# A change to a kernel

A Trainium2 kernel in raw Bass. Each change is traced through the code before it is run; then its result is given, and at the end why.

## The inputs

From the reference program:

~~~python
kernel_name = 'mk_gnn_ffn_d2_gnn_r16_5592f5'
~~~

The reference program's inputs, by name, type and shape:

~~~text
x: float32 [3125, 256]
src: int32 [103125]
dst: int32 [103125]
L0_gnn_W: float32 [4, 64, 256]
L0_gnn_att: float32 [4, 128]
L0_ffn_sW1: float32 [256, 256]
L0_ffn_sb1: float32 [256]
L0_ffn_sW2: float32 [256, 128]
L0_ffn_sb2: float32 [128]
L0_ffn_sW3: float32 [128, 256]
L0_ffn_sb3: float32 [256]
L0_ffn_eW1: float32 [4, 256, 128]
L0_ffn_eb1: float32 [4, 128]
L0_ffn_eW2: float32 [4, 128, 64]
L0_ffn_eb2: float32 [4, 64]
L0_ffn_eW3: float32 [4, 64, 256]
L0_ffn_eb3: float32 [4, 256]
L0_ffn_gW: float32 [256, 4]
L0_ffn_gb: float32 [4]
L1_gnn_W1: float32 [256, 256]
L1_gnn_b1: float32 [256]
L1_gnn_W2: float32 [256, 256]
L1_gnn_b2: float32 [256]
L1_gnn_a: float32 [1]
L1_ffn_attention_mask: float32 [8, 1, 1, 256]
L1_ffn_wr: float32 [256, 1]
L1_ffn_br: float32 [1]
L1_ffn_w1: float32 [256, 1024]
L1_ffn_b1: float32 [1024]
L1_ffn_w2: float32 [1024, 256]
L1_ffn_b2: float32 [256]
~~~

## The kernel

This version passes the check below. Parts that the changes do not touch are left out, as marked.

~~~python
import concourse.bass as bass
from concourse import mybir
from contextlib import ExitStack, contextmanager
import itertools
FP32 = mybir.dt.float32
BF16 = mybir.dt.bfloat16
FP32R = mybir.dt.float32r
I32 = mybir.dt.int32
ALU = mybir.AluOpType
ACT = mybir.ActivationFunctionType
AXX = mybir.AxisListType.X
N = 3125
# ... lines 13 to 15 left out
F = 256
KF = F // 128
HEADS = 4
# ... lines 19 to 24 left out
WIN = 256
# ... lines 26 to 35 left out
QB = U * P
# ... lines 37 to 110 left out
def normalize_batch(v, X, H, MV, rstd, i, hready, t_ready, dve, first):
    for u in range(U):
# ... lines 113 to 115 left out
        v.tensor_scalar(H[:, u, :], X[:, bass.ds(t, 1), :].rearrange("p a f -> p (a f)"),
                        MV[:, bass.ds(t, 1), 0:1].rearrange("p a b -> p (a b)"),
                        rstd[:, bass.ds(t, 1)], ALU.subtract, ALU.mult).then_inc(hready, 1)
# ... lines 119 to 146 left out
def edges_and_projection_phase(k):
# ... lines 148 to 152 left out
    with scope(nc, k) as (sb, pb, sem):
# ... lines 154 to 205 left out
        lo = sb("lo", [P, U, WIN], BF16)
# ... lines 207 to 227 left out
        with nc.Block() as block:
# ... lines 229 to 288 left out
            def _(dve):
# ... lines 290 to 297 left out
                def normalize(i):
# ... lines 299 to 301 left out
                    for t in range(i * U, (i + 1) * U):
                        v.tensor_scalar(X[:, t, :], X[:, t, :], mv[:, t, 0:1], rstd[:, t:t + 1], ALU.subtract, ALU.mult).then_inc(h_ready, 1)
# ... lines 304 to 345 left out
                cut_keys(nc, v, low, win, rel, rq_i, rq_f, rq, lo)
                v.nop().then_inc(cut_ready, 1)
                v.tensor_scalar(short[:, :], thr[:, 1, :], float(N), None, ALU.mult)
                v.tensor_tensor(out=more[:, :], in0=base2[:, 1, :], in1=base2[:, 0, :], op=ALU.subtract)
# ... lines 350 to 447 left out
            def _(pe):
# ... lines 449 to 495 left out
                transpose_cuts(t_, k, rq, lo, ps_q, ps_l).then_inc(cut_psum, 1)
# ... lines 497 to 506 left out
def cut_keys(nc, v, low, win, rel, rq_i, rq_f, rq, lo):
# ... lines 508 to 515 left out
    v.scalar_tensor_tensor(out=lo[:, :, :], in0=rq_f[:, :, :], scalar=-float(P), in1=rel[:, :, :], op0=ALU.mult, op1=ALU.add)
    v.tensor_scalar(rq[:, :, :], rq_f[:, :, :], -1.0, float(P), ALU.max, ALU.min)
    v.drain()
def transpose_cuts(t_, k, rq, lo, ps_q, ps_l):
    for j in range(U):
        for c in range(2):
            n = 2 * j + c
            for cut, ps in ((rq, ps_q), (lo, ps_l)):
# ... lines 524 to 573 left out
def count_phase(k):
    nc = k.nc
    v, a, t_ = nc.vector, nc.scalar, nc.tensor
    with scope(nc, k) as (sb, pb, sem):
# ... lines 578 to 580 left out
        blk = [k.blk, k.kinds_mem[:, 0:T * QB].rearrange("p (t d) -> p t d", t=T)]
# ... lines 582 to 601 left out
        with nc.Block() as block:
# ... lines 603 to 608 left out
            def _(dve):
                top_b = k.top[:, :].unsqueeze(1).to_broadcast([P, T, HEADS])
                v.tensor_tensor(out=src_exp[:, :, :, 0], in0=k.es[:, :, :], in1=top_b, op=ALU.subtract)
# ... lines 612 to 619 left out
                v.tensor_tensor(out=k.dst_exp[:, :, :, 0], in0=u_dst[:, :, :], in1=m_dst[:, :, :], op=ALU.subtract)
                v.tensor_tensor(out=k.dst_exp[:, :, :, 1], in0=k.dst_exp[:, :, :, 1], in1=m_dst[:, :, :], op=ALU.subtract)
# ... lines 622 to 648 left out
                for m in range(EARLY):
# ... lines 650 to 652 left out
                    lower_kinds(k, m).then_inc(k.kinds_done, GROUPS[m][1])
                v.drain()
            @block.scalar
            def _(act):
# ... lines 657 to 661 left out
                def hist_out(j, w, u):
                    act.wait_ge(hist_done, U * (U * j + w) + u + 1)
                    for b, groups in enumerate(HB):
                        n = len(groups) * G
                        last = a.activation(
                            blk[j % 2][:, :, bass.ds(w * P + u * G * U + groups[0] * G, n)],
# ... lines 668 to 738 left out
            def _(sp):
# ... lines 740 to 744 left out
                for j in range(U - 1):
                    sp.wait_ge(blk_done, U * U * (j + 1) + U)
                    sp.wait_ge(blk_stored, 32 * j + 64)
                    for lo_, hi_ in SPLIT:
                        sp.dma_start(k.counts[:, j * QB:(j + 1) * QB].rearrange("(t p) d -> p t d", p=P)[lo_:hi_],
                                     blk[j % 2][lo_:hi_, :, :]).then_inc(blk_stored, 16)
# ... lines 751 to 759 left out
def more_windows_phase(k, r):
    nc = k.nc
    v, t_, g = nc.vector, nc.tensor, nc.gpsimd
    with scope(nc) as (sb, pb, sem):
# ... lines 764 to 769 left out
        rq, lo = (k.kinds_mem[:, (8 + c) * keys:(9 + c) * keys].rearrange("p (u w) -> p u w", u=U) for c in range(2))
# ... lines 771 to 773 left out
        with nc.Block() as block:
# ... lines 775 to 785 left out
            def _(dve):
# ... lines 787 to 792 left out
                cut_keys(nc, v, low, win, rel, rq_i, rq_f, rq, lo)
# ... lines 794 to 799 left out
            def _(pe):
                pe.wait_ge(cut_ready, 1)
                transpose_cuts(t_, k, rq, lo, ps_q, ps_l).then_inc(cut_psum, 1)
def store_last_block(k, sp):
    for lo_, hi_ in SPLIT:
        sp.dma_start(k.counts[:, (U - 1) * QB:N].rearrange("(t p) d -> p t d", p=P)[lo_:hi_],
                     k.blk[lo_:hi_, :, :]).then_inc(k.blk_stored, 16)
# ... lines 807 to 831 left out
def more_counts_phase(k):
    nc = k.nc
    v, t_ = nc.vector, nc.tensor
    with scope(nc) as (sb, pb, sem):
# ... lines 836 to 843 left out
        with nc.Block() as block:
# ... lines 845 to 856 left out
            def _(dve):
                with dve.Fori(0, T) as i:
# ... lines 859 to 876 left out
                    v.tensor_tensor(out=low[:, :, :], in0=acc[:, :, :], in1=high[:, :, :], op=ALU.subtract)
# ... lines 878 to 948 left out
def gat_attend_phase(k, name, planes):
# ... lines 950 to 955 left out
    with scope(nc) as (sb, pb, sem):
# ... lines 957 to 977 left out
        with nc.Block() as block:
# ... lines 979 to 994 left out
            def _(dve):
# ... lines 996 to 1005 left out
                v.tensor_tensor(out=rows[:, 0, :, :].rearrange("p h t -> p t h"), in0=k.ed[:, :, :], in1=ec[:, :, :], op=ALU.subtract)
                v.scalar_tensor_tensor(out=rows[:, 1, :, :].rearrange("p h t -> p t h"), in0=k.ed[:, :, :], scalar=0.01,
                                       in1=ec[:, :, :], op0=ALU.mult, op1=ALU.subtract)
# ... lines 1009 to 1066 left out
                with act.Fori(1, HEADS) as h:
                    head(h, False)
                head_sums(HEADS - 1)
            @block.tensor
            def _(pe):
                pe.wait_ge(rows_ready, 1)
                for j in range(2):
                    t_.transpose(ps[0:HEADS * T, j, 0:P], rows[:, j, :, :].rearrange("p h t -> p (h t)"), k.ident[0:P, 0:P])
                t_.drain().then_inc(rows_psum, 1)
                def back(h, r):
                    pe.wait_ge(head_out, NC * (h + 1) + NC)
                    if r > 0:
                        pe.wait_ge(back_out, NR * h + r)
                    for s in range(min(7, T - 7 * r)):
                        t = 7 * r + s
                        last = t_.transpose(ps_t[0:P, s * D1:(s + 1) * D1], sums[:, t * P:(t + 1) * P], k.ident[0:D1, 0:D1])
                    last.then_inc(back_psum, 1)
                def head(h, first):
                    for t in range(TT):
                        pe.wait_ge(w_done, TT * h + t + 1)
                        if first and t == 0:
                            pe.wait_ge(rowsT_ready, 1)
                        for c in range(NC):
                            n = min(512, N - 512 * c)
                            if t == 0:
                                pe.wait_ge(head_out, NC * h + c + 1)
                            last = t_.matmul(ps[0:D1, c, 0:n], zt[:, t % RC, :], e1[:, t % R1, 512 * c:512 * c + n],
                                             start=(t == 0), stop=(t == TT - 1))
                        last.then_inc(pv_done, 1)
                        if not first and t >= 2 and t % 2 == 0 and (t - 2) // 2 < NR:
                            back(h - 1, (t - 2) // 2)
                head(0, True)
                with pe.Fori(1, HEADS) as h:
                    head(h, False)
                for r in range(NR):
                    back(HEADS - 1, r)
def gat_finish_phase(k):
    nc = k.nc
    v = nc.vector
    with scope(nc) as (sb, pb, sem):
        den = sb("den", [P, HEADS, T], FP32)
        st = sb("fin_bn_st", [P, U, 6], FP32)
        mv = sb("fin_bn_mv", [P, U, 2], FP32)
        x_in = sem("x_in_again")
        with nc.Block() as block:
            @block.sync
            def _(sp):
                sp.dma_start(k.X[:, :, :], k.x.rearrange("(t p) f -> p t f", p=P)).then_inc(x_in, 16)
            @block.vector
            def _(dve):
                v.tensor_scalar(den[:, :, :], k.acc[:, :, :, DH], 1e-16, None, ALU.max)
                v.drain()
                v.reciprocal(den[:, :, :], den[:, :, :])
                v.drain()
                for h in range(HEADS):
                    v.tensor_tensor(out=k.acc[:, h, :, 0:DH], in0=k.acc[:, h, :, 0:DH],
                                    in1=den[:, h, :].unsqueeze(2).to_broadcast([P, T, DH]), op=ALU.mult)
                v.drain()
                dve.wait_ge(x_in, 16)
                for h in range(HEADS):
                    v.tensor_tensor(out=k.X[:, :, h * DH:(h + 1) * DH], in0=k.X[:, :, h * DH:(h + 1) * DH],
                                    in1=k.acc[:, h, :, 0:DH], op=ALU.add)
                v.drain()
                layernorm_stats(nc, dve, v, k.X, st, mv, k.MV)
                v.memset(k.num[:, :, :, :], 0.0)
                v.drain()
GROUPS = ((0, 4), (4, 4), (8, 4), (12, 4), (16, 4), (20, 5))
RING = 3
SLOTS = 13
KINDS = SLOTS * 2 * QB + 4 * U * W3 + 10
EARLY = 2
def slots_of(m):
    first = 4 * (m % RING)
    return first, first + GROUPS[m][1]
def kinds_of(k):
    return k.kinds_mem[:, 0:SLOTS * 2 * QB].rearrange("p (s e d) -> p s e d", s=SLOTS, e=2)
def mask_tile(k, h, t, slot):
    return k.nc.scalar.activation(kinds_of(k)[:, slot, 0, :], k.ed_b[:, h, :], ACT.Relu, scale=MASK_SCALE, bias=k.es_mask[:, t, h:h + 1])
def upper_kinds(k, m):
    t0, n = GROUPS[m]
# ... lines 1147 to 1157 stand in the diff
    v.drain()
    v.reciprocal(k.den[:, :, :, :], k.den[:, :, :, :])
    v.drain()
    v.tensor_tensor(out=k.num[:, :, :, 0:DH], in0=k.num[:, :, :, 0:DH], in1=k.den[:, :, :, :].to_broadcast([P, HEADS, U, DH]), op=ALU.mult)
    v.drain()
def add_heads(v, k, block):
    x = k.X[:, bass.ds(U * block, U), :].rearrange("p u (h d) -> p h u d", h=HEADS)
    v.tensor_tensor(out=x, in0=x, in1=k.num[:, :, :, 0:DH], op=ALU.add)
    v.drain()
def gat_separable_phase(k):
    nc = k.nc
    v, a, t_ = nc.vector, nc.scalar, nc.tensor
    NM = len(GROUPS)
    BANK = ((0, 1, 2, 3, 4), (5, 6, 7, 3, 4))
# ... lines 1172 to 1178 stand in the diff
        cnt, ed_b = k.blk, k.ed_b
        kinds = kinds_of(k)
        sums_at = SLOTS * QB
        slope, both = (k.kinds_mem[:, :].bitcast(FP32)[:, sums_at + c * U * W3:sums_at + (c + 1) * U * W3].rearrange("p (u w) -> p u w", u=U)
                       for c in range(2))
        num, den = k.num, k.den
        st = sb("set_bn_st", [P, U, 6], FP32)
        mv = sb("set_bn_mv", [P, U, 2], FP32)
        minus = k.iota_mem[0:P, 0:WN * HEADS * WQ].rearrange("p (w h c) -> p w h c", w=WN, h=HEADS)
        ps = pb("ps_sets", [128, 8, 512], FP32)
        x_in = sem("x_in_again")
        cnt_in = [sem(f"cnt_in{m}") for m in range(NM)]
        ed_in = [sem(f"ed_in{h}") for h in range(HEADS)]
        mask_done, kinds_done, group_done = k.mask_done, k.kinds_done, sem("group_done")
        bank_done, slope_done, bank_free = sem("bank_done"), sem("slope_done"), sem("bank_free")
        act_passed, staged_out = sem("act_passed"), sem("staged_out")
        def data(b):
            return (b + U - 1) % U
        def free_slot(n):
            s = n % ST_SLOTS
            return k.cut_mem[:, s * ST_ROWS:(s + 1) * ST_ROWS]
        with nc.Block() as block:
            @block.gpsimd
            def _(pool):
                clear_past(k, pool)
            @block.sync
            def _(sp):
                sp.sem_inc(group_done, NM - 1)
                sp.sem_inc(bank_free, 2 * U)
                def load_ed(j, h):
                    for lo_, hi_ in SPLIT:
                        sp.dma_start(ed_b[lo_:hi_, h, :],
                                     k.ed_dram[h, bass.ds(j * U, U), :].rearrange("(a t) p -> a (t p)", a=1).to_broadcast([hi_ - lo_, QB]))\
                            .then_inc(ed_in[h], 16)
                def load_cnt(j, m):
                    t0, n = GROUPS[m]
                    for lo_, hi_ in SPLIT:
                        sp.dma_start(cnt[lo_:hi_, t0:t0 + n, :],
                                     k.counts.rearrange("(t p) d -> p t d", p=P)[lo_:hi_, t0:t0 + n, bass.ds(j * QB, QB)]).then_inc(cnt_in[m], 16)
                def stage(some):
                    for n in some:
                        if n < ST_ATT:
                            fetch_transposed(k, sp, n, free_slot(n))
                        if n >= ST_COUNT + ST_LAG:
                            store_transposed(k, sp, n - ST_LAG, free_slot(n - ST_LAG))
                wait_staged(k, sp, ST_COUNT)
                sp.sem_inc(staged_out, 1)
                sp.wait_ge(mask_done, T)
                sp.wait_ge(k.blk_stored, 32 * U + 32)
                store_last_block(k, sp)
                sp.wait_ge(mask_done, 2 * T)
                for lo_, hi_ in SPLIT:
                    sp.dma_start(k.X[lo_:hi_, :, :], k.x.rearrange("(t p) f -> p t f", p=P)[lo_:hi_]).then_inc(x_in, 16)
                sp.wait_ge(k.blk_stored, 32 * U + 64)
                for b in range(1, U):
                    for h in range(HEADS - 1):
                        sp.wait_ge(mask_done, T * (HEADS * (b - 1) + h + 1))
                        load_ed(b - 1, h)
                        if b > 1:
                            at = ST_COUNT + ST_HEAD * ((HEADS - 1) * (b - 2) + h)
                            stage(range(at, at + ST_HEAD))
                    for m in range(NM):
                        if m == NM - 2:
                            sp.wait_ge(mask_done, T * HEADS * b)
                            load_ed(b - 1, HEADS - 1)
                        sp.wait_ge(kinds_done, T * (HEADS * b - 1) + sum(GROUPS[m]))
                        load_cnt(b - 1, m)
                stage(range(ST_ATT, ST_ATT + ST_LAG))
            @block.scalar
            def _(act):
                def scaled(b, h, some):
                    q = HEADS * b + h
                    for u in some:
                        pos = ORDER.index(u)
                        act.wait_ge(bank_free, U * q + U + pos + 1)
                        act.sem_inc(act_passed, 1)
                        act.wait_ge(bank_done, U * q + pos + 1)
                        act.sem_inc(act_passed, 1)
                        a.activation(slope[:, u, :], ps[0:P, BANK[h % 2][u], WP:WP + W3], ACT.Copy,
                                     scale=k.dst_exp[:, bass.ds(U * data(b) + u, 1), h, 1:2].rearrange("p a e -> p (a e)")).then_inc(slope_done, 1)
                def masks(b, h, m, part, first):
                    t0, n = GROUPS[m]
                    if first and h == 0 and m < EARLY:
                        return
                    if first and h == 0 and m == NM - 1:
                        act.wait_ge(staged_out, 1)
                        act.sem_inc(act_passed, 1)
                    if m == 0 and part[0] == 0 and not first:
                        act.wait_ge(ed_in[h], 32 * b)
                        act.sem_inc(act_passed, 1)
                    if part[0] == 0 and m == RING - 1:
                        if not (first and h == 0):
                            act.wait_ge(bank_done, U * (HEADS * b + h))
                            act.sem_inc(act_passed, 1)
                    elif part[0] == 0:
                        act.wait_ge(group_done, (NM - 1) * (HEADS * b + h) + (m + RING + 1 if m < RING else m - RING + NM))
                        act.sem_inc(act_passed, 1)
                    for s in range(*part):
                        mask_tile(k, h, t0 + s, slots_of(m)[0] + s).then_inc(mask_done, 1)
                def block_masks(b, first):
                    for h in range(HEADS):
                        before = None if first and h == 0 else (b, h - 1) if h else (b - 1, HEADS - 1)
                        for m in range(NM):
                            n = GROUPS[m][1]
                            if m == 1 and before:
                                masks(b, h, m, (0, 2), first)
                                scaled(*before, SHARED)
                                masks(b, h, m, (2, n), first)
                                scaled(*before, OWN)
                            else:
                                masks(b, h, m, (0, n), first)
                block_masks(0, True)
                with act.Fori(1, U) as b:
                    block_masks(b, False)
                scaled(U - 1, HEADS - 1, ORDER)
            @block.vector
            def _(dve):
                def make_kinds(b, h, m):
                    q = HEADS * b + h
                    t0, n = GROUPS[m]
                    if h == 0 and not isinstance(b, int):
# ... lines 1300 to 1310 stand in the diff
                        dve.wait_ge(slope_done, U * q + ORDER.index(u) + 1)
                        if h == 0:
                            v.tensor_copy(k.dst_sums[:, bass.ds(U * data(b) + u, 1), :].rearrange("p a e -> p (a e)"),
                                          ps[0:P, BANK[0][u], 0:2 * WP].rearrange("p (e c) -> p e c", e=2)[:, :, W3:WP].rearrange("p e a -> p (e a)"))
                        v.scalar_tensor_tensor(out=both[:, u, :], in0=ps[0:P, BANK[h % 2][u], 0:W3],
                                               scalar=k.dst_exp[:, bass.ds(U * data(b) + u, 1), h, 0:1].rearrange("p a e -> p (a e)"),
                                               in1=slope[:, u, :], op0=ALU.mult, op1=ALU.add).then_inc(bank_free, 1)
                def add_parts(h):
                    v.tensor_tensor(out=num[:, h, :, :], in0=both[:, :, 0:D1], in1=both[:, :, D1:2 * D1], op=ALU.add)
                    v.drain()
                    v.tensor_tensor(out=num[:, h, :, :], in0=num[:, h, :, :], in1=both[:, :, 2 * D1:W3], op=ALU.add)
                    v.drain()
                def block_kinds(b, first):
                    for h in range(HEADS):
                        before = None if first and h == 0 else (b, h - 1) if h else (b - 1, HEADS - 1)
                        for m in range(NM):
                            if before:
                                if m == 1:
                                    add_full(*before, SHARED)
                                if m == 2:
                                    add_full(*before, OWN)
                                if m == 3:
                                    v.drain()
                                    add_parts((h - 1) % HEADS)
                            if not first:
                                if m == 4 and h == 0:
                                    head_shares(v, k)
                                if m == 5 and h == 0:
                                    add_heads(v, k, data(b - 1))
                                if m == 4 and h == 1:
                                    batch_stats(v, k.X, st, mv, k.MV, data(b - 1))
                            if not (first and h == 0 and m < EARLY):
                                make_kinds(b, h, m)
                v.tensor_scalar(minus[:, :, :, 0:W3], zrows(k)[:, W0:W0 + WN, :, 1, 0:W3], -1.0, None, ALU.mult)
                v.memset(minus[:, :, 0, W3:WP], -1.0)
                v.drain()
                block_kinds(0, True)
                dve.wait_ge(x_in, 32)
                with dve.Fori(1, U) as b:
                    block_kinds(b, False)
                add_full(U - 1, HEADS - 1, ORDER)
                v.drain()
                add_parts(HEADS - 1)
            @block.tensor
            def _(pe):
                parts = zrows(k)
                for j in range(U):
                    for h in range(HEADS):
                        q = HEADS * j + h
                        for m, (t0, n) in enumerate(GROUPS):
                            pe.wait_ge(kinds_done, T * q + t0 + n)
                            turns = [OWN, SHARED] if m == 0 else [SHARED, OWN] if m == NM - 1 else [range(U)]
                            for some in turns:
                                for s in range(n):
                                    t = t0 + s
                                    for u in some:
                                        if t == 0:
                                            pe.wait_ge(bank_free, U * q + ORDER.index(u) + 1 + (U if u in SHARED else 0))
                                        width = WP if h == 0 else W3
                                        z = [parts[:, t, h, e, 0:width] for e in range(2)]
# ... lines 1371 to 1377 stand in the diff
                                            last = t_.matmul(out[1], kind[1], z[1], start=False, stop=(t == T - 1))
                                        if t == T - 1:
                                            last.then_inc(bank_done, 1)
                            if m < NM - 1:
                                last.then_inc(group_done, 1)
HALF = (QB + 1) // 2
HALVES = [(0, HALF), (HALF, QB - HALF)]
def column(ap):
    return ap.rearrange("(p a) -> p a", a=1)
def moe_phase(k):
    nc = k.nc
    v, a, t_ = nc.vector, nc.scalar, nc.tensor
    X, wr = k.X, k.args
    EX, H2 = 4, 64
    NB1 = 6
    PAIRS = EX // 2
    KNOWN = (slice(0, LAST_DATA * U), slice((LAST_DATA + 1) * U, T))
    FO = 2 * (1 + NB1 + PAIRS + 1)
    E1 = EX + 1
    GR = 4 * E1
    with scope(nc, k) as (sb, pb, sem):
        H = sb("h_moe", [P, U, F], FP32)
        HT = sb("hT_moe", [128, KF, QB], FP32)
        st = sb("bn_st_m", [P, U, 6], FP32)
        mv = sb("bn_mv_m", [P, U, 2], FP32)
        MV = k.MV
        std = sb("std_m", [P, T], FP32)
        rstd = sb("rstd_m", [P, T], FP32)
        eps = sb("eps_m", [P, 1], FP32)
        warm = sb("warm_m", [P, 1], FP32)
        w1 = sb("moe_w1", [128, KF, NB1, 128], FP32)
        w2p = sb("moe_w2p", [128, EX, 128], FP32)
        w2s = sb("moe_w2s", [128, KF, 128], FP32)
        w3p = sb("moe_w3p", [128, PAIRS, F], FP32)
        w3s = sb("moe_w3s", [128, F], FP32)
        b3 = sb("moe_b3", [GR, F], FP32)
        b3_hi = sb("moe_b3_hi", [GR, F], FP32)
        b3_lo = sb("moe_b3_lo", [GR, F], FP32)
        b3_parts = sb("moe_b3_parts", [GR, F], FP32R)
        is_hi = sb("moe_is_hi", [GR, 1], FP32)
        is_lo = sb("moe_is_lo", [GR, 1], FP32)
        b1 = sb("moe_b1", [128, NB1], FP32)
        b2p = sb("moe_b2p", [128, PAIRS], FP32)
        b2s = sb("moe_b2s", [128, 1], FP32)
        gw = sb("gate_w", [128, KF, EX], FP32)
        gb = sb("gate_b", [EX, 1], FP32)
        pick_hi = sb("moe_pick_hi", [GR, PAIRS, 128], FP32)
        pick_lo = sb("moe_pick_lo", [GR, PAIRS, 128], FP32)
        pick = sb("moe_pick", [GR, PAIRS, 128], FP32R)
        A1 = sb("moe_a1", [128, NB1, QB], FP32)
        A2p = sb("moe_a2p", [128, PAIRS, QB], FP32)
        A2s = sb("moe_a2s", [128, QB], FP32)
        lgT = sb("gate_logitsT", [EX, QB], FP32)
        lg = sb("gate_logits", [P, U, EX], FP32)
        ge = sb("gate_exp", [P, U, EX], FP32)
        m1 = sb("gate_m1", [P, U, EX], FP32)
        m2 = sb("gate_m2", [P, U, EX], FP32)
        prio = sb("gate_prio", [P, U, EX], FP32)
        g1 = sb("gate_s1", [P, U], FP32)
        g2 = sb("gate_s2", [P, U], FP32)
        g3 = sb("gate_s3", [P, U], FP32)
        g5 = sb("gate_weights", [P, U, GR], FP32)
        g5_parts = g5[:, :, :].rearrange("p u (a b e) -> p u a b e", a=2, b=2)
        gT = sb("gate_weightsT", [GR, QB], FP32R)
        ps_t = pb("ps_tm", [128, 3, 512], FP32)
        ps_f = pb("ps_fm", [128, 2, 512], FP32)
        ps_o = pb("ps_om", [128, 3, 512], FP32)
        line = sb("m_line", [P, U, F], FP32)
        top = sb("m_top_bits", [P, U, F], FP32)
        half = sb("m_half", [P, U], FP32)
        root_i = sb("m_root_i", [P, U], I32)
        root = sb("m_root", [P, U], FP32)
        square = sb("m_square", [P, U], FP32)
        top_split, hi_out = sem("m_top_split"), sem("m_hi_out")
        bias2_in, shared_in = sem("m_bias2_in"), sem("m_shared_in")
        cleared, first_in, bias_in, w_in = sem("m_cleared"), sem("m_first_in"), sem("m_bias_in"), sem("m_w_in")
        b3_in, b3_top, b3_split = sem("m_b3_in"), sem("m_b3_top"), sem("m_b3_split")
        picks_done, stats_done, std_done = sem("m_picks"), sem("m_stats"), sem("m_std")
        h_ready, t_ready, ht_ready = sem("m_h_ready"), sem("m_t_ready"), sem("m_ht_ready")
        f_done, f_out, share_psum, share_out = sem("m_f_done"), sem("m_f_out"), sem("m_share_psum"), sem("m_share_out")
# ... lines 1458 to 1463 left out
        with nc.Block() as block:
# ... lines 1465 to 1498 left out
            def _(pool):
# ... lines 1500 to 1522 left out
                g.tensor_tensor(out=b3_lo[:, :], in0=b3[:, :], in1=b3_hi[:, :], op=ALU.subtract)
# ... lines 1524 to 1531 left out
            def _(dve):
# ... lines 1533 to 1557 left out
                def gates(i):
# ... lines 1559 to 1562 left out
                    v.tensor_tensor(out=lg[:, :, :], in0=logits, in1=bc(g1), op=ALU.subtract)
# ... lines 1564 to 1576 left out
                    v.tensor_tensor(out=g3[:, :], in0=g1[:, :], in1=g3[:, :], op=ALU.subtract)
# ... lines 1578 to 1593 left out
                    for r in range(2):
                        v.tensor_tensor(out=g5_parts[:, :, r, 1, 0:EX], in0=lg[:, :, :], in1=g5_parts[:, :, r, 0, 0:EX], op=ALU.subtract)
                    v.drain().then_inc(g_ready, 1)
                def gated(i):
                    for c in range(PAIRS):
                        for j, (lo, n) in enumerate(HALVES):
                            dve.wait_ge(f_out, FO * i + 2 + 2 * (1 + NB1 + c) + j + 1)
                            dve.wait_ge(share_psum, 2 * PAIRS * i + 2 * c + j + 1)
                            v.tensor_tensor(out=A2p[:, c, lo:lo + n], in0=ps_t[:, j, 0:n], in1=A2p[:, c, lo:lo + n], op=ALU.mult)
# ... lines 1603 to 1628 left out
                def lines(i):
                    for u in range(U):
                        t = i * U + u
                        v.tensor_scalar(line[:, u, :], row_of(X, t), MV[:, bass.ds(t, 1), 0:1].rearrange("p a b -> p (a b)"),
                                        k.rstd[:, bass.ds(t, 1)], ALU.subtract, ALU.mult)
# ... lines 1634 to 1637 left out
                    v.tensor_tensor(out=k.pa[:, bass.ds(i * U, U), 0:F], in0=line[:, :, :], in1=top[:, :, :], op=ALU.subtract)
# ... lines 1639 to 1666 left out
            def _(act):
# ... lines 1668 to 1678 left out
                def layers(i, lines):
                    m = 0
                    for lo, n in HALVES:
                        act.wait_ge(f_done, FO * i + m + 1)
                        a.activation(lgT[:, lo:lo + n], ps_f[0:EX, m % 2, 0:n], ACT.Identity, bias=gb[:, 0:1]).then_inc(f_out, 1)
                        m += 1
                    for o in range(NB1):
                        for lo, n in HALVES:
                            act.wait_ge(f_done, FO * i + m + 1)
                            a.activation(A1[:, o, lo:lo + n], ps_f[:, m % 2, 0:n], ACT.Relu, bias=b1[:, o:o + 1]).then_inc(f_out, 1)
# ... lines 1689 to 1703 left out
                    for c in range(PAIRS):
                        for lo, n in HALVES:
                            act.wait_ge(f_done, FO * i + m + 1)
                            a.activation(A2p[:, c, lo:lo + n], ps_f[:, m % 2, 0:n], ACT.Relu, bias=b2p[:, c:c + 1]).then_inc(f_out, 1)
                            m += 1
                    for lo, n in HALVES:
                        act.wait_ge(f_done, FO * i + m + 1)
                        a.activation(A2s[:, lo:lo + n], ps_f[:, m % 2, 0:n], ACT.Relu, bias=b2s[:, 0:1]).then_inc(f_out, 1)
# ... lines 1712 to 1733 left out
            def _(pe):
# ... lines 1735 to 1744 left out
                def layers(i, first=False):
# ... lines 1746 to 1749 left out
                    for lo, n in HALVES:
                        free(m)
                        for q in range(KF):
                            last = t_.matmul(ps_f[0:EX, m % 2, 0:n], gw[:, q, :], HT[:, q, lo:lo + n], start=(q == 0), stop=(q == KF - 1))
                        last.then_inc(f_done, 1)
                        m += 1
                    for o in range(NB1):
                        if first and o == EX:
                            pe.wait_ge(shared_in, 16 * KF)
                        for lo, n in HALVES:
                            free(m)
                            for q in range(KF):
                                last = t_.matmul(ps_f[:, m % 2, 0:n], w1[:, q, o, :], HT[:, q, lo:lo + n], start=(q == 0), stop=(q == KF - 1))
# ... lines 1763 to 1774 left out
                    for c in range(PAIRS):
                        for j, (lo, n) in enumerate(HALVES):
                            free(m)
                            for e in (2 * c, 2 * c + 1):
                                last = t_.matmul(ps_f[:, j, 0:n], w2p[:, e, :], A1[:, e, lo:lo + n], start=(e % 2 == 0), stop=(e % 2 == 1))
# ... lines 1780 to 1785 left out
                        for j, (lo, n) in enumerate(HALVES):
# ... lines 1787 to 1789 left out
                            t_.matmul(ps_t[:, j, 0:even], pick[:, c, :], gT[:, lo:lo + even], start=True, stop=True).then_inc(share_psum, 1)
                    for j, (lo, n) in enumerate(HALVES):
                        free(m)
                        for q in range(KF):
                            last = t_.matmul(ps_f[:, j, 0:n], w2s[:, q, :], A1[:, EX + q, lo:lo + n], start=(q == 0), stop=(q == KF - 1))
# ... lines 1795 to 1825 left out
def row_dots(v, k, i, junk, some=range(U)):
# ... lines 1827 to 1829 left out
    for u in some:
        t = i * U + u
        v.scalar_tensor_tensor(out=junk[:, u, :], in0=k.X[:, t, :], scalar=k.stat[:, t, 0:1], in1=k.wr_b[:, :],
                               op0=ALU.subtract, op1=ALU.mult, accum_out=k.dot[:, t:t + 1])
# ... lines 1834 to 1843 left out
def rest_rows(v, k, i, rest):
    for u in range(U):
        t = i * U + u
        v.tensor_scalar(rest[:, u, :], k.X[:, t, :], k.stat[:, t, 0:1], k.stat[:, t, 1:2], ALU.subtract, ALU.mult)
# ... lines 1848 to 1869 left out
class Choice:
    def __init__(self, sb, sem, name, tiles, take, groups, memory=None):
# ... lines 1872 to 1896 left out
        self.hi = sb(name + "hi", [P, tiles], FP32)
        self.lo = sb(name + "lo", [P, 2 * self.pairs], BF16)
# ... lines 1899 to 1905 left out
def choice_start(v, s):
    v.memset(s.run[:, 0:1], 0.0)
    if s.T % 2:
        v.memset(s.lo[:, s.T:2 * s.pairs], -1.0)
# ... lines 1910 to 1939 left out
def choice_places(dve, v, k, s, pos, ids, memory_free=lambda: None):
# ... lines 1941 to 1957 left out
    v.tensor_copy(s.hi[:, :], s.hi_i[:, :])
    v.drain()
    v.scalar_tensor_tensor(out=s.lo[:, 0:s.T], in0=s.hi[:, :], scalar=-float(P), in1=pos[:, :], op0=ALU.mult, op1=ALU.add)
    memory_free()
    v.tensor_tensor(out=s.hot_hi[:, :, :], in0=k.tile_no[:, 0:s.NT].unsqueeze(1).to_broadcast([P, s.T, s.NT]),
                    in1=s.hi[:, :].unsqueeze(2).to_broadcast([P, s.T, s.NT]), op=ALU.is_equal)
# ... lines 1964 to 1966 left out
    lo_pairs = s.lo[:, :].rearrange("p (a c) -> p a c", c=2)
# ... lines 1968 to 1992 left out
def convolutions_phase(k, name, counts, countsT, later):
# ... lines 1994 to 2011 left out
    with scope(nc, later) as (sb, pb, sem):
# ... lines 2013 to 2052 left out
        with nc.Block() as block:
# ... lines 2054 to 2219 left out
            def _(dve):
# ... lines 2221 to 2228 left out
                def split(n, i):
                    v.tensor_scalar(tmp[:, :, :].bitcast(I32), full[:, :, :].bitcast(I32), HI_MASK, None, ALU.bitwise_and)
                    v.drain().then_inc(top_done, 1)
                    v.tensor_tensor(out=ROWS[(n + 1) % 2][:, bass.ds(i * U, U), 0:F], in0=full[:, :, :], in1=tmp[:, :, :],
                                    op=ALU.subtract).then_inc(lo_done, 1)
# ... lines 2234 to 2270 left out
                def means_out(n, i, some=range(U)):
                    q = U * n + i
                    for kk in some:
# ... lines 2274 to 2283 left out
                        hi, lo = ps[0:P, kk, F:2 * F], ps[0:P, kk, 0:F]
# ... lines 2285 to 2288 left out
                        v.scalar_tensor_tensor(out=first[:, kk, :], in0=lo, scalar=share, in1=rows, op0=ALU.mult, op1=ALU.add)
                        v.drain()
                        v.scalar_tensor_tensor(out=(k.last_rows if end else full)[:, kk, :], in0=hi, scalar=share, in1=first[:, kk, :],
# ... lines 2292 to 2300 left out
                def layernorm(out, i):
                    for u in range(U):
                        t = i * U + u
                        v.tensor_scalar(out[:, u, :], row_of(X, t), k.MV[:, bass.ds(t, 1), 0:1].rearrange("p a b -> p (a b)"),
                                        rstd[:, bass.ds(t, 1)], ALU.subtract, ALU.mult)
# ... lines 2306 to 2393 left out
            def _(act):
# ... lines 2395 to 2400 left out
                def hi(n, i):
# ... lines 2402 to 2423 left out
                for n in range(3):
                    if n == 0:
                        widen(0, 0, {U - 1: last_root, 2 * U + 2: lambda: hi(-1, U - 1)})
                    else:
                        widen(n, 0, {3 * U + 2: lambda: hi(n - 1, U - 1)})
                    with act.Fori(1, U) as i:
                        widen(n, i, {3 * U + 2: lambda: hi(n, i - 1)})
                widen(3, 0, {3 * U + 2: lambda: hi(2, U - 1)})
# ... lines 2432 to 2445 left out
def ffn_phase(k):
# ... lines 2447 to 2451 left out
    GROUP = ((0, 3), (3, NTS - 3), (NTS, 3), (NTS + 3, NT - NTS - 3))
# ... lines 2453 to 2457 left out
    def cols(g):
        t0, n = GROUP[g]
        return sum(ROWS[t0:t0 + n])
    def banks(g):
        t0, n = GROUP[g]
        return [list(range(s, min(s + 2, n))) for s in range(0, n, 2)]
    BANKN = [len(banks(g)) for g in range(NGR)]
    with scope(nc) as (sb, pb, sem):
# ... lines 2466 to 2502 left out
        with nc.Block() as block:
# ... lines 2504 to 2519 left out
            def _(pool):
# ... lines 2521 to 2527 left out
                for g in range(EARLY_GROUPS, NGR):
                    t0, n = GROUP[g]
                    for c in range(t0, t0 + n):
# ... lines 2531 to 2538 left out
            def _(dve):
                def normalize(g):
                    t0, n = GROUP[g]
                    dve.wait_ge(rows_in[g], 16 * n)
                    for c in range(t0, t0 + n):
                        x = rows(c)
                        v.tensor_scalar(H[0:ROWS[c], c, :], x[:, 0:F], x[:, F:F + 1], x[:, F + 1:F + 2], ALU.subtract, ALU.mult).then_inc(h_ready, 1)
                    v.drain()
                def add_rows(g):
                    t0, n = GROUP[g]
                    for c in range(t0, t0 + n):
# ... lines 2550 to 2552 left out
                def last_weights():
# ... lines 2554 to 2558 left out
                    for u in range(U):
                        t = L * U + u
                        v.scalar_tensor_tensor(out=junk[:, u, :], in0=X[:, t, :], scalar=k.stat[:, t, 0:1], in1=k.wr_b[:, :],
                                               op0=ALU.subtract, op1=ALU.mult, accum_out=k.dot[:, t:t + 1])
# ... lines 2563 to 2579 left out
                def results(g):
                    t0, n = GROUP[g]
                    for b, tiles in enumerate(banks(g)):
                        dve.wait_ge(o_done, sum(BANKN[0:g]) + b + 1)
                        for i, u in enumerate(tiles):
                            c = t0 + u
# ... lines 2586 to 2588 left out
                        for u in tiles:
                            c = t0 + u
# ... lines 2591 to 2632 left out
            def _(act):
                a.activation(warm[:, :], k.eps[:, :], ACT.Gelu_apprx_tanh)
                def copies(g):
                    t0, n = GROUP[g]
                    for b, tiles in enumerate(banks(g)):
                        act.wait_ge(t_ready, sum(BANKN[0:g]) + b + 1)
                        for i, u in enumerate(tiles):
                            m = ROWS[t0 + u]
# ... lines 2641 to 2656 left out
            def _(pe):
                def transposes(g):
                    t0, n = GROUP[g]
                    for b, tiles in enumerate(banks(g)):
                        if g:
                            pe.wait_ge(ht_ready, sum(BANKN[0:g]))
                        for i, u in enumerate(tiles):
                            c = t0 + u
# ... lines 2665 to 2683 left out
                def results(g, after={}):
                    t0, n = GROUP[g]
                    pe.wait_ge(f_out, HB8 * (g + 1))
                    for b, tiles in enumerate(banks(g)):
                        if g > 1:
                            pe.wait_ge(o_free, sum(BANKN[0:g - 2]) + min(b + 1, BANKN[g - 2]))
                        for i, u in enumerate(tiles):
                            m = ROWS[t0 + u]
# ... lines 2692 to 2717 left out
    for engine in (nc.sync, nc.gpsimd, nc.vector, nc.scalar, nc.tensor):
        engine.nop()
def program(nc, **args):
# ... lines 2721 to 2738 left out
    with scope(nc) as (sb, pb, sem):
        k.win_in, k.more_in = sem("win_in"), sem("more_in")
        k.blk_stored, k.ed_first = sem("blk_stored"), sem("ed_first")
        k.mask_done, k.kinds_done = sem("mask_done"), sem("kinds_done")
# ... lines 2743 to 2765 left out
        with nc.sbuf_tensor("iota_mem", [128, GROUPS[2][1] * HEADS * WQ], BF16) as k.iota_mem, nc.sbuf_tensor("arena", [P, ARENA], BF16) as k.arena:
# ... lines 2767 to 2770 left out
            with nc.sbuf_tensor("ed_rows", [P, HEADS, QB], FP32) as k.ed_b, nc.sbuf_tensor("blk", [P, T * QB + 1], BF16) as blk_mem, \
                    nc.sbuf_tensor("kinds_mem", [128, KINDS], BF16) as k.kinds_all:
                k.kinds_mem = k.kinds_all[0:P]
                k.blk = blk_mem[:, 0:T * QB].rearrange("p (t d) -> p t d", t=T)
# ... lines 2775 to 2848 left out
~~~

## The check

Each version is built for the chip and then run in the instruction-level simulator with its race detector on. The run must end, and the outputs must be finite and agree with the reference within bounds. A version can fail by a data race, a semaphore race, a deadlock, NaN or inf, wrong values, a read of memory that it has not written, or a refusal by the build. The simulator fills memory that was never written with NaN and refuses most reads of bytes that still belong to an earlier tile. The race detector takes semaphore waits and drains, with what follows from them, as order. Queue order serves between TensorE's matmuls and transposes, except in the row-tile case below; on another engine it does not order a compute instruction's write after an earlier compute instruction's read, whatever the distance. It also counts as data races, when nothing orders them, two engines on one PSUM bank and 32-partition quadrant, reads included; two matmuls from different row tiles of one tiling mode into one bank and quadrant; and two Pool instructions in which different Q7 cores both read or both write the same 16 partitions, the cores being counted from each operand's start partition. A wait on an engine's compute instruction covers its earlier compute instructions. Most reads of SBUF or PSUM bytes last written under another tensor's name are refused, padding included.

## Change 1, to the kernel above

~~~diff
--- before.py
+++ after.py
@@ -1147,11 +1147,12 @@
     lo, hi = slots_of(m)
     kinds = kinds_of(k)
     return k.nc.vector.tensor_tensor(out=kinds[:, lo:hi, 0, :], in0=kinds[:, lo:hi, 0, :], in1=k.blk[:, t0:t0 + n, :], op=ALU.min)
-def lower_kinds(k, m):
+def lower_kinds(k, m, skip=0):
     t0, n = GROUPS[m]
     lo, hi = slots_of(m)
     kinds = kinds_of(k)
-    return k.nc.vector.tensor_tensor(out=kinds[:, lo:hi, 1, :], in0=k.blk[:, t0:t0 + n, :], in1=kinds[:, lo:hi, 0, :], op=ALU.subtract)
+    return k.nc.vector.tensor_tensor(out=kinds[:, lo + skip:hi, 1, :], in0=k.blk[:, t0 + skip:t0 + n, :], in1=kinds[:, lo + skip:hi, 0, :],
+                                     op=ALU.subtract)
 LAST_DATA = U - 2
 def head_shares(v, k):
     v.tensor_scalar(k.den[:, :, :, :], k.num[:, :, :, DH:D1], 1e-16, None, ALU.max)
@@ -1172,7 +1173,7 @@
     ORDER = (3, 4, 0, 1, 2)
     SHARED, OWN = (3, 4), (0, 1, 2)
     WHOLE = 2
-    WHOLE_HEADS = (0, 1)
+    WHOLE_TILES = (4, 4, 2, 2)
     W0, WN = GROUPS[WHOLE]
     SETS = U * HEADS
     with scope(nc, k) as (sb, pb, sem):
@@ -1300,11 +1301,12 @@
                         dve.wait_ge(cnt_in[m], 32 * b)
                     dve.wait_ge(mask_done, T * q + t0 + n)
                     above = upper_kinds(k, m)
-                    if m == WHOLE and h in WHOLE_HEADS:
+                    skip = WHOLE_TILES[h] if m == WHOLE else 0
+                    if skip == n:
                         above.then_inc(kinds_done, n)
                         return
                     v.drain()
-                    lower_kinds(k, m).then_inc(kinds_done, n)
+                    lower_kinds(k, m, skip).then_inc(kinds_done, n)
                 def add_full(b, h, some):
                     q = HEADS * b + h
                     for u in some:
@@ -1371,7 +1373,7 @@
                                         out = [ps[0:P, BANK[h % 2][u], e * WP:e * WP + width] for e in range(2)]
                                         kind = [kinds[:, slots_of(m)[0] + s, e, u * P:(u + 1) * P] for e in range(2)]
                                         t_.matmul(out[0], kind[0], z[0], start=(t == 0), stop=False)
-                                        if m == WHOLE and h in WHOLE_HEADS:
+                                        if m == WHOLE and s < WHOLE_TILES[h]:
                                             t_.matmul(out[1], kind[0], minus[:, s, h, 0:width], start=False, stop=False)
                                             last = t_.matmul(out[1], cnt[:, t, u * P:(u + 1) * P], z[1], start=False, stop=False)
                                         else:
~~~

### Trace

1. The diff, hunk by hunk.
 - Hunk 1: `lower_kinds` gains `skip=0`. Its output, `k.blk` and `kinds` slices start `skip` tiles later.
 - Hunk 2: `WHOLE_HEADS = (0, 1)` becomes `WHOLE_TILES = (4, 4, 2, 2)`, indexed by head.
 - Hunk 3: `make_kinds` (VectorE) sets `skip` for group 2. It returns early if `skip == n`, otherwise it drains and calls `lower_kinds(k, m, skip)`. The semaphore touched is `kinds_done`.
 - Hunk 4: the TensorE branch test becomes `s < WHOLE_TILES[h]`. The buffers read are `minus`, `cnt` (which is `k.blk`), `kinds` and `parts` (from `zrows(k)`); the banks written are `ps`.

2. Sizes. `QB = U * P`, and five `u` values appear in `ORDER`, so U = 5. The groups end at 20 + 5, so T = 25 with N = 3125 and P = 125. HEADS is 4 and NM is 6. `WHOLE = 2` gives `GROUPS[2] = (8, 4)`, and `slots_of(2)` has first slot 4 * 2 = 8, so the slots are 8 to 11.

3. Shapes in hunk 1. With skip 2, the output is `kinds[:, 10:12, 1, :]`, in0 is `k.blk[:, 10:12, :]` and in1 is `kinds[:, 10:12, 0, :]`; all are two tiles by 640. With skip 0 the slices are the old ones, which covers the other caller `lower_kinds(k, m).then_inc(k.kinds_done, GROUPS[m][1])`. All operands are in SBUF and start at partition 0, so the instruction is legal for VectorE.

4. Do the two engines agree on which tiles have a lower kind?
 - Heads 0 and 1: skip is 4 = n, so no lower kind is made, and TensorE takes the `minus` branch for s = 0..3. This matches the old behaviour.
 - Heads 2 and 3: lower kinds are made for slots 10 and 11. TensorE takes the `minus` branch for s = 0, 1 (tiles 8, 9) and reads `kind[1]` for s = 2, 3.
 - No stale `kinds[:, 8:10, 1]` is read in these groups.
 - For groups other than 2, `skip` is 0 and n is 4 or 5, so the early return is not taken.

5. Is `minus` written for heads 2 and 3? `v.tensor_scalar(minus[:, :, :, 0:W3], ..., -1.0, None, ALU.mult)` covers all four heads and all WN = 4 tiles. The columns `W3:WP` are set only for head 0, and `width = WP if h == 0 else W3`, so heads 2 and 3 read only 0:W3. A drain follows, and `block_kinds` comes after it, so the `kinds_done` counts that TensorE awaits for group 2 follow those writes. This is closed.

6. Arithmetic. kind1 is cnt minus kind0, so kind1 · z1 equals kind0 · (−z1) + cnt · z1. The two matmuls for tiles 8 and 9 give that sum in the same accumulation, with `start=False`. The stop sits at t = 24 in group 5, outside the new branch. The values agree if the operands stand still.

7. `kinds_done` counts. Group 2 still increments by n = 4 once on each path. On the mixed path the increment sits on the lower instruction, after `v.drain()`, so it covers the upper one too. TensorE waits `T * q + t0 + n`, which is unchanged. No new cycle of waits arises.

8. Who overwrites `cnt`, and when? TensorE now reads `cnt[:, t, u * P:(u + 1) * P]` for tiles 8 and 9 in heads 2 and 3 as well. The writer is `load_cnt(b - 1, m)`, which rewrites `cnt[lo_:hi_, t0:t0 + n, :]`, preceded by `sp.wait_ge(kinds_done, T * (HEADS * b - 1) + sum(GROUPS[m]))`. For b = 1, m = 2 that is 25 * 3 + 12 = 87.

9. Head 2 first (b = 1, q = 2). `kinds_done` at 87 means VectorE finished head 3, group 2. VectorE had waited `mask_done` 75 + 12 = 87. On ScalarE, `masks` at m = RING − 1 = 2 waits `bank_done` at U * 3 = 15 for q = 3, so all five banks of head 2 were complete. `bank_done` is raised by the last matmul at t = 24, after tiles 8 and 9. Head 2's reads therefore precede the DMA, and heads 0 and 1 do so all the more.

10. Head 3 (q = 3). TensorE waits `pe.wait_ge(kinds_done, T * q + t0 + n)` = 75 + 12 = 87 before its group 2 matmuls. The DMA of group 2 waits for that same 87. Both are released by the same VectorE increment, one to read tiles 8 and 9 of `cnt`, the other to overwrite tiles 8 to 11.

11. Does another wait on the SP queue hold the DMA behind those matmuls?
 - Before m = 2 the queue holds `wait_staged(k, sp, ST_COUNT)`, waits on `mask_done` up to 25 * 3 = 75 (those before `load_ed` included), the waits of m = 0 and 1 (`kinds_done` 79 and 83), and `blk_stored`.
 - The `mask_done` wait of 100 for `load_ed(b - 1, HEADS - 1)` stands at m = NM − 2 = 4, after the group 2 load.
 - `stage` is called only in the head loop and only for b > 1, before the m loop; the bodies of its helpers are left out.
 - At b = 1 none of these speaks of `group_done` or `bank_done` for q = 3. The load has no wait on TensorE's head 3 progress.

12. Could `mask_done` or `kinds_done` carry it indirectly? `kinds_done` 87 depends on masks up to 87, whose ScalarE wait for m = 2 reaches `bank_done` 15, that is head 2 only. TensorE's group 2 matmuls of head 3 cannot even start before 87, so nothing that precedes 87 can cover them. The order is missing on every schedule.

13. Was this hazard present before? Previously head 3 used `kinds[:, s, 1]` in group 2, and only VectorE read `cnt` there; `kinds_done` covered that read. The new TensorE read is what the wait does not cover. A middle trip behaves alike: b = 3 gives 25 * 11 + 12 = 287, and TensorE at q = 11 waits 275 + 12 = 287. So does the last, b = 4: 25 * 15 + 12 = 387 on both sides. In the final data block (q = 19) no load follows.

14. The Trainium skill's DMA page says an author's ordering comes from semaphores, with the issuing engine waiting before dispatch. Here SP dispatches on a value that says nothing of TensorE. Twenty matmuls of `kind[0]` and `cnt` work at tiles 8 and 9 (five `u`, two tiles, two extra each) may also run behind TensorE's backlog, while the DMA replaces their counts.

15. Weighing. The build has legal operands, no added tensor and an unchanged `minus` allocation. Counts and waits close without deadlock. The fault is an unordered DMA write of `cnt` tiles 8 and 9 against TensorE's reads for head 3, first at b = 1 with both sides released at `kinds_done` 87. Wrong values would be only possible, depending on timing; the missing order is certain, so the race detector is expected to report a data race first.

Verdict before the run: it fails with a data race (chance of passing: 4 in 100).

### Result

The version failed with a data race.

~~~text
RaceCondition: Single-core race (core 0)
READ(blk) without proper synchronization with prior op WRITE(blk) that updates cnt_in2 to 16, but this READ only waited on cnt_in2 >= 0. The prior op is SDMA packets on HWDGE queue of SP (qSPDynamicHW) engines 0,1,2,3,4,5,6,7,8,9,10,11,12,13,14,15 (#106 on engine 0).
Prior Instruction I-6330 :  SP DMACopy wait:S[kinds_done]>=87 out=[dt.bfloat16@blk_set+5000:[[15626, 112], [625, 4], [1, 625]]] in=[dt.bfloat16@counts_set+3125000:[[3125, 112], [390625, 4], [1, 625]]] queue=qSPDynamicHW mode=Copy oob_is_err=True cce_op=AluOpType.bypass single_packet=False ant_dge_precooked=True  update:S[cnt_in2]+=16
Current Instruction I-9105 :  PE Matmult out=[dt.float32@ps_sets_set+2756:[[4096, 125], [1, 195]]] in=[dt.bfloat16@arena_set+14200:[[40000, 125], [1, 195]], dt.bfloat16@blk_set+5000:[[15626, 125], [1, 125]]] start_tensor_calc=False stop_tensor_calc=False tile_size=(128, 128) tile_position=(0, 0) 
~~~

## Trying a fix

Step 10 found it: I-6330 is the SP load released by kinds_done>=87 that rewrites tiles 8 to 11 (blk+5000); I-9105 reads cnt tile 8, u = 0, into bank 5, an odd head's bank. SP must also await group 2 of that head on group_done.

~~~diff
--- before.py
+++ after.py
@@ -1244,4 +1244,6 @@
                             load_ed(b - 1, HEADS - 1)
                         sp.wait_ge(kinds_done, T * (HEADS * b - 1) + sum(GROUPS[m]))
+                        if m == WHOLE:
+                            sp.wait_ge(group_done, (NM - 1) * HEADS * b + m + 1)
                         load_cnt(b - 1, m)
                 stage(range(ST_ATT, ST_ATT + ST_LAG))
~~~

`group_done` starts at 5 and gains 5 per head, so head 3's group 2 brings it to 5 + 15 + 3 = 23, the new wait at b = 1. It follows the last `cnt` read. TensorE reaches that group on loads already issued, so no cycle of waits is seen. SP's own initial increment precedes the wait, and TensorE's later ones are ordered after those counted. The left-out `stage` helpers, now reached later, are the small remaining risk. Chance of passing: 93 in 100.

The patched version passed the check.

The run confirms that waiting for 23 at b = 1 closes the reported race; the patched version was not run on a chip. The patch cures the fault and keeps `WHOLE_TILES`. It gives up the overlap of group 2's refill, and of what SP issues after it, with TensorE's head 3 matmuls of that group, tiles 10 and 11 included.

## Why change 1 failed

The deciding rule is in code and message: a wait orders only what its increment covers. Before the change only VectorE read group 2 of `cnt` in head 3, and `kinds_done` covered that; heads 0 and 1 were covered through `bank_done`. The Trainium skill says DMA order must come from a semaphore wait before issue, so a chip can also read replaced counts; that is not run.

The trace in hindsight. The forecast was right, and for the right cause. Steps 10 to 12 decided it.

Step 11 is false where it says "`stage` is called only in the head loop and only for b > 1": `stage(range(ST_ATT, ST_ATT + ST_LAG))` also runs after all the loads, too late to order any of them. The same step noted that the bodies of the staging helpers are left out; the message shows they gave no order here.

Step 3 is false in its size: the slices are two tiles by 625, since `QB` is 5·125, and the message prints 625; nothing later rests on the 640. Step 14 is too wide where it says that the value "says nothing of TensorE": by step 9 it does imply that head 2 is done, and only head 3 is uncovered. Its "two extra each" is also false: for each `u` and tile the branch issues two matmuls into `out[1]` in place of one, so ten of the twenty are extra, and ten read `cnt`.

Step 9 rests on the printed `bank_done` wait. The version before the change passed with such reads in heads 0 and 1; the run of the patched version does not test head 2 separately, because the added wait for 23 also covers TensorE's earlier heads.

To carry over. When a change makes TensorE read a buffer that previously only VectorE read at that point, check that the next DMA into that buffer is ordered after those matmuls, by its own wait or through other waits, and not just after the VectorE increment that also releases them.
